# A change to a kernel

A Trainium2 kernel in Tile. Each change is traced through the code before it is run; then its result is given, and at the end why.

## The inputs

From the reference program:

~~~python
kernel_name = 'mk_gnn_resnorm_d4_gnn_r16_f1b5cd'
~~~

The reference program's inputs, by name, type and shape:

~~~text
x: float32 [6250, 160]
src: int32 [100000]
dst: int32 [100000]
edge_attr_16: float32 [100000, 16]
edge_attr_3: float32 [100000, 3]
edge_attr_4: float32 [100000, 4]
edge_attr_64: float32 [100000, 64]
node_vec1: float32 [6250, 1]
L0_gnn_gamma_s: float32 [64]
L0_gnn_beta_s: float32 [64]
L0_gnn_gamma_v: float32 [32]
L0_gnn_Ws_src: float32 [64, 64]
L0_gnn_Wv_src: float32 [32, 32]
L0_gnn_Ws_dst: float32 [64, 64]
L0_gnn_Wv_dst: float32 [32, 32]
L0_gnn_W_rbf: float32 [16, 224]
L0_gnn_W_alpha: float32 [96, 64]
L0_gnn_alpha_dot: float32 [1, 4, 16]
L0_gnn_Ws_val: float32 [96, 64]
L0_gnn_Wv_val: float32 [128, 32]
L0_gnn_Wg: float32 [64, 32]
L0_gnn_w2_ss: float32 [64]
L0_gnn_w2_sv: float32 [64]
L0_gnn_w2_vs: float32 [32]
L0_gnn_w2_vv0: float32 [32]
L0_gnn_w2_vv1: float32 [32]
L0_gnn_Ws_vlin: float32 [96, 64]
L0_gnn_Wv_vlin: float32 [128, 32]
L0_gnn_Wps: float32 [64, 64]
L0_gnn_Wpv: float32 [32, 32]
L1_gnn_W_skip0: float32 [64, 96]
L1_gnn_W_skip1: float32 [32, 32]
L1_gnn_W_nl0: float32 [64, 64]
L1_gnn_W_nl1: float32 [32, 32]
L1_gnn_W_fc1: float32 [64, 64]
L1_gnn_W_fc2: float32 [64, 224]
L1_gnn_W_out_s: float32 [96, 96]
L1_gnn_W_out_v: float32 [128, 32]
L2_gnn_Wfc1: float32 [16, 64]
L2_gnn_Wfc2: float32 [64, 192]
L2_gnn_Wsc0: float32 [64, 64]
L2_gnn_Wsc1: float32 [32, 32]
L2_gnn_Wl1_0: float32 [64, 64]
L2_gnn_Wl1_1: float32 [32, 32]
L2_gnn_Wl2_s: float32 [96, 64]
L2_gnn_Wl2_v: float32 [96, 32]
L2_gnn_Wa: float32 [96, 1]
L3_gnn_lin1_ws: float32 [64, 64]
L3_gnn_lin1_wv: float32 [32, 32]
L3_gnn_fc_w1: float32 [64, 64]
L3_gnn_fc_w2: float32 [64, 224]
L3_gnn_sc_ws: float32 [64, 96]
L3_gnn_sc_wv: float32 [32, 32]
L3_gnn_lin2_ws: float32 [96, 96]
L3_gnn_lin2_wv: float32 [128, 32]
~~~

## The kernel

This version passes the check below. Parts that the changes do not touch are left out, as marked.

~~~python
import math
from contextlib import ExitStack
import concourse.bass as bass
import concourse.tile as tile
from concourse import mybir
from concourse._compat import with_exitstack
from concourse.bass import ds
from concourse.masks import make_identity
F32 = mybir.dt.float32
I32 = mybir.dt.int32
AF = mybir.ActivationFunctionType
ALU = mybir.AluOpType
AX = mybir.AxisListType
PSUM = bass.MemoryType.PSUM
DRAM = bass.MemoryType.DRAM
P = 128
CH = 56
JB = 7
NJ = 4
S, V = 64, 32
# ... lines 21 to 23 left out
GR = 8
WN = 64
WC = 3
WM = 32
# ... lines 28 to 40 left out
def kernel_body(ctx: ExitStack, tc: tile.TileContext, t: dict, out: bass.AP):
    nc = tc.nc
    vec, act, pe, pool = nc.vector, nc.scalar, nc.tensor, nc.gpsimd
# ... lines 44 to 49 left out
    class Grid:
        def __init__(self, n, cut=None):
            self.n, self.cut = n, cut or self
            self.blocks = [(sum(n[:b]), m) for b, m in enumerate(n)]
            self.place = [(b, j) for b, m in enumerate(n) for j in range(m)]
        def parts(self, b):
            j0, m = self.blocks[b]
            return [(j - j0, k, slice(j * P, (j + k) * P)) for j, k in self.cut.blocks if j0 <= j < j0 + m]
# ... lines 58 to 67 left out
    NCH = NIT * CH
# ... lines 69 to 71 left out
    NW0 = -(-NCH // WC)
    NBLK0 = NP // WM
    def late_at(b):
        j0, m = blocks[b]
        c = NCH if b == len(blocks) - 1 else min(NCH, -(-(j0 + m) * P * NCH // NP) + 2 * WC)
        return (c - 1) // (2 * WC) + LAG
    def ahead():
# ... lines 79 to 95 left out
        for b, (j0, m) in enumerate(lead.blocks):
# ... lines 97 to 101 left out
            for k, x in enumerate(("root", "invert", "scale", "save")):
# ... lines 103 to 113 left out
    before = const.tile([P, P], F32, name="before")
# ... lines 115 to 180 left out
    with tc.tile_pool(name="prep", bufs=1) as prep:
# ... lines 182 to 215 left out
        with tc.tile_pool(name="prep_ps", bufs=2, space=PSUM) as ps, tc.tile_pool(name="prep_sb", bufs=3) as sb:
            for c in range(0, NCH, P):
# ... lines 218 to 221 left out
                act.copy(yt[0:m, :], pt[0:m, :])
# ... lines 223 to 235 left out
    with tc.tile_pool(name="win", bufs=1) as sb, tc.tile_pool(name="winp", bufs=1, space=PSUM) as ps:
# ... lines 237 to 247 left out
        one = sb.tile([1, P], F32, name="one")
        vec.memset(one, 1.0)
        def first_nodes(o, b0, bad, n):
            fb = sb.tile([1, NCH], F32, name="fb")[:, 0:n]
            vec.tensor_scalar(fb, b0, -1.0, float(NP), ALU.mult, ALU.add)
            vec.tensor_mul(fb, fb, bad)
            vec.tensor_add(o, fb, b0)
# ... lines 255 to 265 left out
        pe.matmul(pb, one, fb2, start=True, stop=True)
# ... lines 267 to 269 left out
        for h in range(2):
            q = slice(h * WN, (h + 1) * WN)
# ... lines 272 to 294 left out
        def highest(b0, n, K):
            hi = [sb.tile([1, NCH], F32, name=f"hi{i}")[:, 0:n] for i in range(2)]
            vec.memset(hi[0][:, 0:K], -FAR)
            vec.tensor_copy(hi[0][:, K:], b0[:, 0 : n - K])
            step, i = K, 0
            while step < n:
                vec.tensor_copy(hi[1 - i][:, 0:step], hi[i][:, 0:step])
                vec.tensor_tensor(hi[1 - i][:, step:], hi[i][:, step:], hi[i][:, 0 : n - step], ALU.max)
                step, i = step * 2, 1 - i
# ... lines 304 to 323 left out
        b0 = bad[:, 0, 0:NW0]
        vec.tensor_copy(d, di.rearrange("p a c -> p (a c)"))
        vec.tensor_copy(b0, d[0:1, 0:NCH:WC])
        hi = highest(b0, NW0, tab_n[2])
        vec.tensor_sub(bad[:, 1, 0:NW0], b0, hi)
        vec.tensor_scalar(bad[:, 1, 0:NW0], bad[:, 1, 0:NW0], float(WM), None, ALU.is_lt)
        pw = spread(bad, NW0)
        for h in range(4):
            pool.iota(li[h * WM : (h + 1) * WM, :], pattern=[[0, 1]], base=0, channel_multiplier=1)
        vec.tensor_copy(lane0, li)
        first_nodes(win0B, b0, bad[:, 1, 0:NW0], NW0)
        bd = sb.tile([P, NCH], F32, name="bd")
        vec.tensor_copy(bd[:, 0:NW0], pw[:, 1, 0:NW0])
        nb = sb.tile([P, NCH], F32, name="nb")
        for q in range(WC):
            m = -(-(NCH - q) // WC)
            dq = d[:, q:NCH:WC]
            bq, sq = nb[:, 0:m], r[:, 0:m]
            vec.tensor_sub(bq, dq, pw[:, 0, 0:m])
            vec.tensor_scalar(sq, bq, 0.0, None, ALU.is_lt)
            vec.tensor_scalar(bq, bq, float(WM), None, ALU.is_ge)
            vec.tensor_add(bq, bq, sq)
            vec.tensor_tensor(a[:, q:NCH:WC], bq, bd[:, 0:m], ALU.max)
        early = sb.tile([P, 1], F32, name="early")
        for b, (j0, m) in enumerate(blocks):
            c = min(NCH, (late_at(b) - LAG + 1) * 2 * WC)
            nxt = min(NCH, (late_at(b + 1) - LAG + 1) * 2 * WC) if b + 1 < len(blocks) else NCH
            if c < nxt:
                pool.memset(nb[:, c:nxt], float((j0 + m) * P))
        pool.memset(nb[:, 0 : min(NCH, (late_at(0) - LAG + 1) * 2 * WC)], 0.0)
        vec.tensor_tensor(r, d, nb, ALU.is_lt)
# ... lines 355 to 359 left out
        b0 = bad[:, 0, :]
        d = sb.tile([P, NCH], F32, name="d")
        vec.tensor_copy(d, di.rearrange("p a c -> p (a c)"))
        vec.tensor_copy(b0, d[0:1, :])
        hi = highest(b0, NCH, tab_n[0])
        vec.tensor_sub(bad[:, 1, :], b0, hi)
        vec.tensor_scalar(bad[:, 1, :], bad[:, 1, :], float(WM0), None, ALU.is_lt)
        pw = spread(bad, NCH)
        first_nodes(win0A, b0, bad[:, 1, :], NCH)
# ... lines 369 to 382 left out
        nb = sb.tile([P, NCH], F32, name="nb")
        vec.tensor_scalar(nb, pw[:, 0, 0:NCH], bf[:, 0:1], None, ALU.add)
        far = sb.tile([P, NCH], F32, name="far")
        vec.tensor_scalar(far, bd, -FAR, None, ALU.mult)
        vec.tensor_add(nb, nb, far)
        for g in range(4):
            q = slice(32 * g, 32 * g + 32)
            vec.tensor_copy(win0F[q, :], nb[q, g // 2 : NCH : 2])
        nb = sb.tile([P, NCH], F32, name="nb")
        vec.tensor_sub(nb, d, pw[:, 0, 0:NCH])
        vec.tensor_scalar(r, nb, 0.0, None, ALU.is_lt)
        vec.tensor_scalar(nb, nb, float(WM0), None, ALU.is_ge)
        vec.tensor_add(nb, nb, r)
        vec.tensor_tensor(a, nb, bd, ALU.max)
# ... lines 397 to 423 left out
        def __init__(self, ps, shared=0, name="nodes", grid=None):
# ... lines 425 to 431 left out
    def turned(sb, ps, x, name):
# ... lines 433 to 436 left out
        act.copy(xt, pt)
        return xt
    class Post:
# ... lines 440 to 444 left out
        def load(self, b):
            x = self.at["x", b] = self.sb.tile([P, NJ, F], F32, name="x", bufs=3 if self.lean else 5)
            for at, k_, q_ in self.grid.parts(b):
# ... lines 448 to 467 left out
        def save(self, b):
            for at, k_, q_ in self.grid.parts(b):
# ... lines 470 to 474 left out
    class Sums(Post):
# ... lines 476 to 478 left out
        def load(self, b):
            super().load(b)
            l, (j0, m) = self.l, self.grid.blocks[b]
            for k in range(tab_n[l]):
                for q, x in enumerate(tabs[l][k]):
                    n, w = x.shape[0], x.shape[2]
                    o = self.sb.tile([P, n, NJ * w], F32, name=f"tb{q}", bufs=2 if self.lean else {1: 9, 2: 6, 3: 6}[l])
                    for at, k_, q_ in self.grid.parts(b):
# ... lines 487 to 491 left out
            for at, k_, q_ in self.grid.parts(b):
                nc.sync.dma_start(sk[:, at : at + k_, :], by_part(skip[l][q_, :]))
            self.at["sk", b] = sk
        def begin(self, i):
# ... lines 496 to 504 left out
            for at, i, m in {2: [(288, slice(0, 1), 161), (0, slice(1, 4), 96)], 3: [(0, slice(0, 4), 160)]}[l]:
# ... lines 506 to 509 left out
        def turn(self, i):
# ... lines 511 to 521 left out
            for k0 in range(0, n, 4):
# ... lines 523 to 525 left out
                for k, (lo, m, *_) in enumerate(part):
                    m = P if k < full else m
                    pe.transpose(pt[0:m, k, :], xs[:, lo : lo + m], ident)
                act.copy(xt[:, k0 : k0 + full, :], pt[:, 0:full, :])
                if full < len(part):
                    m = part[-1][1]
                    act.copy(xt[0:m, k0 + full, :], pt[0:m, full, :])
        def out(self, i):
# ... lines 534 to 539 left out
            for k, (lo, m, m_w, at, first, last) in enumerate(self.w):
# ... lines 541 to 571 left out
    class Heads(Post):
        def __init__(self, sb, ps, w):
            super().__init__(sb, ps, w, 0)
        def load(self, b):
            j0, m = self.grid.blocks[b]
            q = slice(j0 * P, (j0 + m) * P)
# ... lines 578 to 619 left out
        def out(self, i):
# ... lines 621 to 630 left out
            act.copy(self.y(b)[:, j, :], po[:, 0:F])
# ... lines 632 to 680 left out
    class Pre0:
# ... lines 682 to 687 left out
        def out(self, i):
# ... lines 689 to 696 left out
            act.copy(self.at["f", b][:, :, j, :], po)
        def store(self, b):
            j0, m = self.grid.blocks[b]
            f = self.at.pop(("f", b))
            for k in range(2):
                for at, k_, q_ in self.grid.parts(b):
                    nc.sync.dma_start(by_part(feat[k][q_, :]), f[:, k, at : at + k_, :])
    class Pre:
# ... lines 705 to 710 left out
        def out(self, i):
# ... lines 712 to 729 left out
            for o, p_ in pairs:
                if l == 1:
                    act.copy(o, p_)
                else:
                    act.activation(o, p_, AF.Copy, scale=A[:, i : i + 1])
        def store(self, b):
            l, (j0, m) = self.l, self.grid.blocks[b]
            f, k = self.at.pop(("f", b))
            for at, k_, q_ in self.grid.parts(b):
# ... lines 739 to 749 left out
    def node_phase(post, pre):
# ... lines 751 to 753 left out
        with tc.manual_schedule():
            for b in range(2):
                post.load(b)
            for i in range(J + D + 2):
# ... lines 758 to 769 left out
                for b, (j0, m) in enumerate(grid.blocks):
# ... lines 771 to 775 left out
    class Woven:
        def __init__(self, post, pre):
            self.ops = {}
            for b, (j0, m) in enumerate(blocks):
# ... lines 780 to 783 left out
                for j in range(m):
                    for k, f in enumerate((post.begin, post.turn, post.out)):
# ... lines 786 to 790 left out
                for j in range(m):
                    for k, f in enumerate((pre.turn, pre.out)):
# ... lines 793 to 797 left out
        def step(self, s):
# ... lines 799 to 806 left out
            tp[:, :, 0:P].rearrange("p g (k c) -> p g k c", k=2), bc(fs, 2, 2), w[:, :, 0:P].rearrange("p g (k c) -> p g k c", k=2)
        )
        yield vec.tensor_mul(vb[:, :, :, 0:V], fv, wv(128))
        d = sb.tile([P, G, 3, V], F32, name="u_d", bufs=1)
        yield vec.tensor_mul(d, fv, bc(sh[:, :, 0:3], 3, V))
        yield vec.tensor_add(d[:, :, 0, :], d[:, :, 0, :], d[:, :, 1, :])
        yield vec.tensor_mul(
            tp[:, :, 320:384].rearrange("p g (i c) -> p g i c", i=2), d[:, :, 0:3:2, :], bc(w[:, :, 160:192], 2, 2)
        )
        q = sb.tile([P, G, 3, V], F32, name="u_q", bufs=1)
        yield vec.tensor_mul(q, fv, wv(192))
        e = sb.tile([P, G, 3, V], F32, name="u_e", bufs=1)
        yield vec.tensor_mul(d[:, :, 0:2, :], q[:, :, 1:3, :], bc(sh[:, :, 2:4], 3, V))
        vec.tensor_mul(d[:, :, 2, :], q[:, :, 0, :], bc(sh[:, :, 1], 2, V))
        yield vec.tensor_mul(e[:, :, 0, :], q[:, :, 2, :], bc(sh[:, :, 1], 2, V))
        yield vec.tensor_mul(e[:, :, 1:3, :], q[:, :, 0:2, :], bc(sh[:, :, 2:4], 3, V))
        yield vec.tensor_sub(vb[:, :, :, V : 2 * V], d, e)
    def gather(o, table, idx):
        pool.indirect_dma_start(
            out=o,
            out_offset=None,
            in_=table,
            in_offset=bass.IndirectOffsetOnAxis(ap=idx, axis=0),
        )
    def scatter_rows4(sb_, tables, first, x, op):
        at = 0
        for tab in tables:
            for i in range(tab.shape[0]):
                idx = first
                if i:
                    idx = sb_.tile([WM, 1], I32, name="idx")
                    vec.tensor_scalar(idx, first, i * NROWS, None, ALU.add)
                pool.indirect_dma_start(
                    out=tab.rearrange("i n w -> (i n) w"),
                    out_offset=bass.IndirectOffsetOnAxis(ap=idx, axis=0),
                    in_=x[at : at + WM, 0 : tab.shape[2]],
                    in_offset=None,
                    compute_op=op,
                )
                at += WM
    class Pair23:
        BLOCKS = {
            2: (10, [[(5, 1, 5)], [(0, 1, 3)], [(1, 1, 3)], [(1, 1, 2), (4, 1, 1)]]),
            3: (13, [[(8, 1, 5)], [(2, 1, 5)], [(0, 1, 5)], [(1, 1, 3), (5, 2, 2)]]),
        }
        def __init__(self, l, w, sb, ps, ns, gi, rel, y, e_at, rows, prs, os):
            self.l, self.w, self.sb, self.ps, self.ns = l, w, sb, ps, ns
            self.gi, self.rel, self.y, self.e_at, self.rows, self.prs, self.os = gi, rel, y, e_at, rows, prs, os
            self.n = sum(ns)
            self.mate, self.paired = None, False
            self.halves = [h for h in range(2) if ns[h]]
        def edges(self):
            nin, m = self.w["nin"], WC * P
            if self.mate:
                self.e = self.mate.e2[:, 1]
                return
            e = self.e2 = self.sb.tile([2 * nin, 2, m], F32, name="e", bufs=3)
            self.e = e[:, 0]
            for h in self.halves:
                q = slice(h * nin, (h + 1) * nin)
                if self.paired:
                    x = self.e_at(0, 4 * WC).rearrange("i (s h c) -> i s h c", s=2, h=2)
                    nc.sync.dma_start(e[q], x[:, :, h, :])
                else:
                    nc.sync.dma_start(e[q, 0, 0 : self.ns[h] * P], self.e_at(h * WC, self.ns[h]))
        def bases(self):
            _, self.base = nc.values_load_multi_w_load_instructions(
                self.rows, engines=(mybir.EngineType.SP,), min_val=0, max_val=NP
            )
        def load(self):
            self.f = self.sb.tile([P, 2 * WC, F], F32, name="f", bufs=3)
            for c in range(self.n):
                yield gather(self.f[:, c, :], feat[self.l + 1][:, :], self.gi[:, c : c + 1])
        def hidden(self):
            w, m = self.w, self.ns[0] * P
            ph = self.ps.tile([P, 512], F32, name="ph", bufs=1)
            lo = self.ns[1] * P
            for q, k in ((slice(0, lo), 2 * w["nin"]), (slice(lo, m), w["nin"])):
                if q.start < q.stop:
                    pe.matmul(ph[:, q], w["w1"][0:k, :], self.e[0:k, q], start=True, stop=True)
# ... lines 887 to 901 stand in the diff
            oy4 = oy.rearrange("p c (i m) -> p c i m", i=4)[:, 0:n]
            eq = (bc(self.rel, 2, WM), bc(iota_n[:, 0:WM], 1, n), ALU.is_equal)
            if self.l == 2:
                vec.tensor_tensor(oy4[:, :, 0, :], *eq)
                vec.tensor_mul(oy4[:, :, 1:4, :], bc(oy4[:, :, 0, :], 2, 3), bc(self.y[:, :, 1:4], 3, WM))
            else:
                on = self.sb.tile([P, 2 * WC, WM], F32, name="on", bufs=2)
                vec.tensor_tensor(on[:, 0:n], *eq)
                vec.tensor_mul(oy4, bc(on[:, 0:n], 2, 4), bc(self.y, 3, WM))
        def products(self):
            l, n = self.l, self.n
            self.pr = next(self.prs)
            pr = self.pr[:, 0:n]
            f, ww = self.f[:, 0:n], self.ww[:, 0:n]
            fs, fv = f[:, :, 0:S], f[:, :, S:F].rearrange("p g (i c) -> p g i c", i=3)
            lo = 8 if l == 3 else 5
            pb = pr[:, :, 0 : (lo + 5) * V].rearrange("p g (b c) -> p g b c", c=V)
            wy = ww
            if l == 2:
                wy = self.sb.tile([P, 2 * WC, 96], F32, name="wy", bufs=1)[:, 0:n]
                vec.tensor_mul(wy, ww[:, :, 0:96], bc(self.y[:, :, 0], 2, 96))
            def pairs(b0, b1, y, w):
                vec.tensor_mul(pb[:, :, b0 : b1 + 1 : b1 - b0, :], fv[:, :, 0:3:2, :], bc(w, 2, 2))
                vec.tensor_mul(pb[:, :, y, :], fv[:, :, 1, :], w)
            if l == 3:
                vec.tensor_mul(pr[:, :, 2 * V : 4 * V], fs, ww[:, :, 96:160])
                pairs(6, 7, 0, ww[:, :, 160:192])
                pairs(1, 4, 5, ww[:, :, 192:224])
            else:
                vec.tensor_mul(pr[:, :, V : 3 * V], fs, ww[:, :, 96:160])
                pairs(0, 4, 3, ww[:, :, 160:192])
            vec.tensor_mul(pr[:, :, lo * V : (lo + 2) * V], fs, wy[:, :, 0:S])
# ... lines 934 to 957 stand in the diff
        def add_to(self, h):
            scatter_rows4(self.sb, tabs[self.l][h], self.rows[h], self.o[h], ALU.add)
    def edge_loop23(l, w, res, nodes):
        ft = {2: "es16T", 3: "ef64T"}[l]
        def rotating(sb, k):
            nb = Pair23.BLOCKS[l][0]
            ts = [sb.tile([P, 2 * WC, nb * V + (l == 2)], F32, name=f"pr{i}") for i in range(k)]
            if l == 2:
                for x in ts:
                    vec.memset(x[:, :, nb * V : nb * V + 1], 1.0)
            while True:
                yield from ts
        def rows_of(sb, k):
            ts = [sb.tile([P, 161 if l == 2 else 160], F32, name=f"o{i}") for i in range(k)]
            if l == 2:
                for x in ts:
                    vec.memset(x, 0.0)
            while True:
                yield from ts
        with ExitStack() as c0:
            sb = c0.enter_context(tc.tile_pool(name=f"sb{l}", bufs=1))
            ps = c0.enter_context(tc.tile_pool(name=f"ps{l}", bufs=1, space=PSUM))
            nsb = c0.enter_context(tc.tile_pool(name=f"nodes_in{l}", bufs=2))
            woven = Woven(*nodes(nsb, Banks(ps, 2)))
            prs = rotating(sb, 3)
            os = rows_of(sb, 8)
            xs = []
            NPAIR = -(-NW0 // 2)
            with tc.manual_schedule():
                for s in range(max(NPAIR + LAG, woven.n)):
                    if s < NPAIR:
                        c0 = s * 2 * WC
                        ns = [max(0, min(WC, NCH - c0 - h * WC)) for h in range(2)]
                        q = slice(c0, c0 + sum(ns))
                        def e_at(c, n, c0=c0):
                            return t[ft][:, (c0 + c) * P : (c0 + c + n) * P]
                        rows = win0B[:, 2 * s : 2 * s + 2]
                        x = Pair23(l, w, sb, ps, ns, res["src"][:, q], res["rel"][:, q], res["y"][:, q, 0:4], e_at, rows, prs, os)
                        if s % 2 and xs[s - 1].paired:
                            x.mate = xs[s - 1]
                        x.paired = c0 + 4 * WC <= NCH
                        xs.append(x)
                    x0, x1, x2, x3, _, x5, x6 = (xs[s - k] if 0 <= s - k < NPAIR else None for k in range(7))
                    load = x1.load() if x1 else iter(())
                    if x6:
                        x6.bases()
                        x6.write(0)
                    if x0:
                        x0.edges()
                    for _ in range(3):
                        next(load, None)
                    if x5:
                        x5.sums(0)
                    if x2:
                        x2.hidden()
                    if x5 and 1 in x5.halves:
                        x5.sums(1)
                    if x3:
                        x3.places()
                        x3.weights()
                        x3.products()
                    if x6 and 1 in x6.halves:
                        x6.write(1)
                    for _ in load:
                        pass
                    woven.step(s)
        with ExitStack() as c1:
            n = nc.values_load(todo0[0:1, 0:1], min_val=0, max_val=NIT)
            it = c1.enter_context(tc.For_i(0, n, 1))
            c2 = c1.enter_context(ExitStack())
            io = c2.enter_context(tc.tile_pool(name=f"late{l}", bufs=1))
            rows = ds(it * P, P)
            far = io.tile([P, CH], F32, name="far")
            nc.sync.dma_start(far, late0e[rows, :])
            si = io.tile([P, CH], I32, name="si")
            nc.sync.dma_start(si, t["src_col"][rows, :])
            y = io.tile([P, CH, 4], F32, name="y")
            nc.sync.dma_start(y, t["ea5"][rows, :].rearrange("p (c i) -> p c i", i=5)[:, :, 0:4])
            at = io.tile([P, 1], F32, name="at")
            vec.tensor_copy(at, lane0)
# ... lines 1038 to 1045 left out
            ri = sb.tile([WM, 1], I32, name="ri")
            vec.tensor_copy(ri, at[0:WM, :])
            vec.tensor_scalar(at, at, float(WM), None, ALU.add)
            for c0 in range(0, CH, 2 * WC):
                ns = [max(0, min(WC, CH - c0 - h * WC)) for h in range(2)]
                q = slice(c0, c0 + sum(ns))
                def e_at(c, n, c0=c0):
                    return t[ft][:, ds(it * (CH * P) + (c0 + c) * P, n * P)]
                x = Pair23(l, w, sb, ps, ns, si[:, q], rel[:, q], y[:, q, :], e_at, [ri, ri], prs, os)
# ... lines 1055 to 1069 left out
    class Group1:
# ... lines 1071 to 1075 left out
        def load(self):
# ... lines 1077 to 1081 left out
            if self.rel is None:
                self.dn = sb.tile([P, H * P], I32, name="dn", bufs=2)
                for h in range(2):
                    q = slice(h * WN, (h + 1) * WN)
# ... lines 1086 to 1099 left out
        def masks(self):
            sb, H = self.sb, GR // 2
            self.same = sb.tile([P, GR, P], F32, name="same", bufs=5)
# ... lines 1103 to 1106 left out
            else:
                on = sb.tile([P, H, 2, WN], F32, name="on", bufs=1)
# ... lines 1109 to 1115 left out
                act.copy(self.ot, pt)
            m = sb.tile([P, GR, P], F32, name="earlier", bufs=1)
# ... lines 1118 to 1120 left out
            r = sb.tile([P, GR], F32, name="row", bufs=1)
# ... lines 1122 to 1124 left out
        def hidden(self):
            ph = self.ps.tile([P, 512], F32, name="ph", bufs=1)
            pe.matmul(ph, self.w["w1"], self.e, start=True, stop=True)
            self.hid = self.sb.tile([P, 512], F32, name="hid", bufs=2)
            act.activation(self.hid, ph, AF.Relu)
        def features(self, c):
            if c == 0:
                self.fw = self.sb.tile([P, GR, F + 224], F32, name="fw", bufs=2)
            H, w2 = GR // 2, self.w["w2"]
            pf = [self.ps.tile([P, 512], F32, name="pf", bufs=2)[:, 0 : F + 224] for h in range(2)]
            for h in range(2):
                q = slice(h * S, (h + 1) * S)
                pe.matmul(pf[h][:, F:], self.hid[q, c * P : (c + 1) * P], w2[q, :], start=True, stop=True)
            for h in range(2):
                q = slice(h * WN, (h + 1) * WN)
                pe.matmul(pf[h][:, 0:F], self.ot[q, c * P : (c + 1) * P], self.xw[q, :], start=True, stop=True)
            for h in range(2):
                act.copy(self.fw[:, h * H + c, :], pf[h])
# ... lines 1143 to 1145 left out
        def turn(self, c):
# ... lines 1147 to 1150 left out
            act.copy(self.xts[c], pt)
# ... lines 1152 to 1159 left out
        def directed(self, p):
# ... lines 1161 to 1163 left out
            act.copy(lv[:, 0], z[:, :, 96:192])
            vec.tensor_mul(t_, bc(z[:, :, 192:224], 2, 3), bc(self.sh[:, 2 * p : 2 * p + 2, 0:3], 3, V))
            vec.tensor_add(lv[:, 1], t_.rearrange("p c i v -> p c (i v)"), z[:, :, 0:96])
        def sums(self, p):
# ... lines 1168 to 1173 left out
            act.copy(o, po[:, :, 0:192])
# ... lines 1175 to 1183 left out
    def edge_loop1(w, res, nodes):
        H = GR // 2
        tables = [x[0][0] for x in tabs[1]]
        with ExitStack() as c0:
# ... lines 1188 to 1208 left out
            with tc.manual_schedule():
                for u in range(min(AHEAD), 0):
                    ahead(u)
                for st in range(NG + 5):
                    if st < NG:
                        g = st
                        s = slice(g * GR, (g + 1) * GR)
# ... lines 1216 to 1262 left out
        with ExitStack() as c2:
# ... lines 1264 to 1277 left out
            at = io.tile([P, 1], F32, name="at")
# ... lines 1279 to 1289 left out
            for g in range(CH // GR):
                s = slice(g * GR, (g + 1) * GR)
# ... lines 1292 to 1310 left out
    class Window0:
        def __init__(self, w, sb, ps, n, k, radial, dst, gi, y, yc, ids, node_idx, rows, tps):
# ... lines 1313 to 1317 left out
            self.t, self.z, self.pa = {}, {}, {}
            self.f = self.xt = self.th = self.q = self.val = self.a = self.pz = self.po = None
            self.groups = [(g, c) for g, c in enumerate(ORDER0) if c < n]
# ... lines 1321 to 1332 left out
            self.on = self.sb.tile([P, 2, P], F32, name="on", bufs=3)
# ... lines 1334 to 1339 left out
        def ends(self):
            self.wf = self.ps.tile([P, WC0, 512], F32, name="wf", bufs=1)
            for g, c in self.groups:
                q = slice(32 * g, 32 * g + WM0)
                pe.matmul(self.wf[:, c, 0:F], self.on[q, c // 2, :], self.fw[q, :], start=True, stop=True)
        def weights(self):
            for g, c in self.groups:
                q = slice(32 * g, 32 * g + 32)
# ... lines 1348 to 1354 left out
        def product1(self, piece):
# ... lines 1356 to 1359 left out
            if piece == 0:
                vec.tensor_mul(o[:, :, 0:2, 0:S], bc(f[:, :, 0:S], 2, 2), w[:, :, 0:128].rearrange("p c (b k) -> p c b k", k=S))
            elif piece == 1:
                vec.tensor_mul(o[:, :, :, 96:P], fv, bc(w[:, :, 128:160], 2, 3))
            elif piece == 2:
# ... lines 1365 to 1381 left out
        def turned(self, c):
            if self.xt is None:
                self.xt = self.sb.tile([P, 3, WC0, P], F32, name="xt", bufs=2)
            act.copy(self.xt[:, :, c, :], self.t[c][:, 0 : 3 * P].rearrange("p (k e) -> p k e", k=3))
# ... lines 1386 to 1429 left out
        def channels(self):
            n, e = self.n, self.np * P
            self.cp = pt = self.bank()[:, 0:e]
            for h in range(2):
                q = slice(h * S, (h + 1) * S)
# ... lines 1435 to 1447 left out
            row = self.row = sb.tile([P, 2, HW], F32, name="row", bufs=6)
# ... lines 1449 to 1477 left out
            self.py = self.sb.tile([P, WC0, 4, S], F32, name="py", bufs=2)
            p = self.pe[:, 0 : n * S].rearrange("p (c m) -> p c m", m=S)
            vec.tensor_mul(self.py[:, 0:n], bc(p, 2, 4), bc(self.y, 3, S))
        def sums(self, p):
            self.pa[p] = pa = self.bank()
            for h in range(2):
                c = 2 * p + h
                py = self.py[:, c].rearrange("p i m -> p (i m)")
                pe.matmul(pa[:, h * 256 : (h + 1) * 256], self.val[:, c, 0:P], py, start=True, stop=True)
        def summed(self, p):
            if self.a is None:
                self.a = self.sb.tile([P, 2, 2, 8, 32], F32, name="a", bufs=2)
            act.copy(self.a[:, p], self.pa[p].rearrange("p (h k m) -> p h k m", h=2, k=8))
# ... lines 1491 to 1498 left out
        def summed_z(self):
# ... lines 1500 to 1502 left out
            act.copy(self.az[:, :, 0 : 2 * m], z)
# ... lines 1504 to 1539 left out
    class Radial:
        def __init__(self, sb, yb, parts, m):
            self.sb, self.yb, self.parts, self.m = sb, yb, parts, m
            self.yr = None
        def load(self, k):
            m = self.m
            if k not in self.parts:
# ... lines 1547 to 1550 left out
            e, y = self.parts[k]
# ... lines 1552 to 1554 left out
        def turn(self):
            m, yr, yb = self.m, self.yr, self.y
            for q in [slice(0, P)] if len(self.parts) == 4 else [slice(32 * g, 32 * g + 32) for g in self.parts]:
# ... lines 1558 to 1580 left out
    def edge_loop0(w, res):
        with tc.tile_pool(name="sb0", bufs=1) as sb, tc.tile_pool(name="ps0", bufs=1, space=PSUM) as ps:
# ... lines 1583 to 1614 left out
            def group(s):
# ... lines 1616 to 1619 left out
                return (
                    Radial(sb, yb, {g: (e[:, c::WC0, :], y[:, c::WC0, :]) for g, c in enumerate(ORDER0)}, m),
# ... lines 1622 to 1624 left out
            with tc.manual_schedule():
                for s in range(NST + max(x[0] for x in STEP0)):
                    if s < NST:
                        c0 = s * WC0
                        q = slice(c0, c0 + WC0)
# ... lines 1630 to 1644 left out
        with ExitStack() as c2:
# ... lines 1646 to 1669 left out
            tps, yb = rotating(sb, 1), with_ones(sb, 1, 1)
            flat = tabs[0][0][0].rearrange("i n w -> (i n) w")
            for c in range(CH):
                e = t["es16T"][:, ds(it * (CH * P) + c * P, P)].rearrange("i (c p) -> i c p", p=P)
                yrow = y_rows[ds(it * CH + c, 1), :].rearrange("(o c) p -> o c p", o=1)
                radial = Radial(sb, yb, {g: (e, yrow) for g, k in enumerate(ORDER0) if k < 2}, 1)
                dst = late0[ds(it * CH + c, 1), :].rearrange("(o c) p -> o c p", o=1)
                x = Window0(
                    w, sb, ps, 2, 0, radial, Ends(sb, [dst, dst], 1), [si[:, c : c + 1]] * 2, y[:, c, :, 0:4],
                    y[:, c, :, 1:6], ids, gi, None, tps,
                )
                old = sb.tile([P, HW], F32, name="old")
                gather(old, flat, gh)
                for name in (
                    "edges 0", "edges 1", "nodes", "radial_load", "radial_turn", "ends_load", "masks", "others", "ends",
                    "weights", "features", "dots", "dot 1", "dot 2", "product1 0", "product1 1", "product1 2", "product1 3",
                    "turn 0", "turned 0", "linear 0", "tanh 0", "directed 0", "turn 1", "turned 1", "linear 1", "tanh 1",
                    "directed 1", "crossed", "joined 0", "joined 1", "gates", "values", "gated", "channels", "leak", "leaky",
                    "scores", "largest", "negated", "exps", "denominators", "by_edge", "weighted", "sums 0", "summed 0",
                    "sums_z 0", "summed_z", "outputs 0", "even", "odd",
                ):
                    name, *arg = name.split()
                    arg = [old] if name in ("largest", "exps", "odd") else [int(k) for k in arg]
                    getattr(x, name)(*arg)
                pool.indirect_dma_start(
                    out=flat,
                    out_offset=bass.IndirectOffsetOnAxis(ap=gh, axis=0),
                    in_=x.row[:, 0, :],
                    in_offset=None,
                    compute_op=ALU.bypass,
                )
    def resident(wp):
        si = wp.tile([P, NIT, CH], I32, name="r_src")
        nc.sync.dma_start(si, t["src_col"].rearrange("(a p) c -> p a c", p=P))
        sf = wp.tile([P, NCH], F32, name="r_srcf")
        vec.tensor_copy(sf, si.rearrange("p a c -> p (a c)"))
        di = wp.tile([P, NIT, CH], I32, name="r_dst")
        nc.sync.dma_start(di, t["dst_col"].rearrange("(a p) c -> p a c", p=P))
        rel = wp.tile([P, NCH], F32, name="r_rel")
        vec.tensor_copy(rel, di.rearrange("p a c -> p (a c)"))
        fi = wp.tile([1, NW0], F32, name="r_first")
        vec.tensor_copy(fi, rel[0:1, 0:NCH:WC])
        one = wp.tile([1, P], F32, name="r_one")
        vec.memset(one, 1.0)
        with tc.tile_pool(name="r_ps", bufs=1, space=PSUM) as ps:
            pb = ps.tile([P, NW0], F32, name="r_pb")
            pe.matmul(pb, one, fi, start=True, stop=True)
            for q in range(WC):
                r = rel[:, q:NCH:WC]
                vec.tensor_sub(r, r, pb[:, 0 : r.shape[-1]])
        y = wp.tile([P, NCH, 4], F32, name="r_y")
        with tc.tile_pool(name="r_sb", bufs=1) as sb:
            y5 = sb.tile([P, NIT, CH * 5], F32, name="r_y5")
            nc.sync.dma_start(y5, t["ea5"].rearrange("(a p) m -> p a m", p=P))
            act.copy(y, y5.rearrange("p a (c i) -> p (a c) i", i=5)[:, :, 0:4])
            nc.sync.dma_start(y_l1.rearrange("(a p) m -> p a m", p=P), y.rearrange("p (a c) i -> p a (c i)", a=NIT))
        return {
            "src": si.rearrange("p a c -> p (a c)"),
            "srcf": sf,
            "rel": rel,
            "y": y,
        }
    res = resident(ctx.enter_context(tc.tile_pool(name="resident", bufs=1)))
    def edge_weights(wp, l):
        n = f"L{l}_gnn_"
        w1, w2 = {1: ("W_fc1", "W_fc2"), 2: ("Wfc1", "Wfc2"), 3: ("fc_w1", "fc_w2")}[l]
        nin, wn = (16, 192) if l == 2 else (64, 224)
        a = wp.tile([2 * nin, P], F32, name="w1")
        vec.memset(a, 0.0)
        b = wp.tile([P, wn], F32, name="w2")
        for h in range(2):
            q = slice(h * S, (h + 1) * S)
            nc.sync.dma_start(a[h * nin : (h + 1) * nin, q], t[n + w1])
            if l == 1:
                nc.sync.dma_start(b[q, :], t[n + w2])
            else:
                for to, lo, m in ((0, 0, S), (S, 128, V), (96, S, S), (160, 160, wn - 160)):
                    nc.sync.dma_start(b[q, to : to + m], t[n + w2][:, lo : lo + m])
        if l != 1:
            vec.tensor_scalar(b, b, 0.125, None, ALU.mult)
# ... lines 1750 to 1763 stand in the diff
                ("l1", P, [(0, 0, ws[0:S, :]), (S, 96, wv[0:S, :])]),
                ("l2", S, [(0, 0, wv[S:P, :]), (S, V, wv[S:P, :])]),
                ("l3", 160, [(0, 0, wv[S:P, :]), (S, V, ws[S:96, :]), (96, V, ws[S:96, :])]),
            ):
                w[k] = wp.tile([P, m], F32, name=k)
                vec.memset(w[k], 0.0)
                for row, at, x in parts:
                    nc.sync.dma_start(w[k][row : row + x.shape[0], at : at + x.shape[1]], x)
                vec.tensor_scalar(w[k], w[k], 1.0 / 32.0, None, ALU.mult)
        return w
    def out_weights(wp, l):
        n = f"L{l}_gnn_"
        if l == 2:
            ws, wv, cols, vat, r = t[n + "Wl2_s"], t[n + "Wl2_v"], F + 1, S, 1.0 / math.sqrt(96.0)
        else:
            ws, wv, cols, vat, r = t[n + "lin2_ws"], t[n + "lin2_wv"], 192, 96, None
        rows = 448 if l == 2 else 640
        nk = -(-rows // P)
        big = wp.tile([P, nk, cols], F32, name="big")
        vec.memset(big, 0.0)
        def put(row, src, lo, scale=None):
            m, c = src.shape
            while m:
                k, p = row // P, row % P
                q = min(m, P - p)
                at = big[p : p + q, k, lo : lo + c]
                nc.sync.dma_start(at, src[0:q, :])
                if scale is not None:
                    vec.tensor_scalar(at, at, scale, None, ALU.mult)
                src, row, m = src[q:, :], row + q, m - q
        def scalars(row, a, b):
            put(row, ws[a:b, :], 0)
            if l == 2:
                put(row, t[n + "Wa"][a:b, :], F)
        def vectors(row, a, b, i, sign=1.0):
            put(row, wv[a:b, :], vat + i * V, None if sign == 1.0 else sign)
        lo = 288 if l == 2 else 0
        scalars(lo, 0, S)
        for i in range(3):
            vectors(lo + S + i * V, S, 96, i)
        if l == 2:
            for i, (s_, d_) in enumerate(((32, 0), (96, 160), (192, 256))):
                vectors(s_, 0, S, i)
                scalars(d_, S, 96)
            vec.tensor_scalar(big, big, r, None, ALU.mult)
        else:
            for i, (s_, d_, c_) in enumerate(
                ((160, 288, {1: 256, 2: 224}), (384, 320, {0: 352, 2: 448}), (512, 608, {0: 480, 1: 576}))
            ):
                vectors(s_, 0, S, i)
                scalars(d_, S, 96)
                for j, at in c_.items():
                    vectors(at, 96, P, 3 - i - j, -1.0 if (j - i) % 3 == 1 else 1.0)
            vec.tensor_scalar(big[:, :, 0:96], big[:, :, 0:96], 0.25 / math.sqrt(96.0), None, ALU.mult)
            vec.tensor_scalar(big[:, :, 96:192], big[:, :, 96:192], 0.25 / math.sqrt(128.0), None, ALU.mult)
        return [(k * P, min(P, rows - k * P), big[0 : min(P, rows - k * P), k, :], 0, k == 0, k == nk - 1) for k in range(nk)]
    def node_weights(wp, l, tag=""):
        s8, s32 = 0.125, 1.0 / math.sqrt(32.0)
        fs, fv, ks, kv, a, b = {
            1: ("L1_gnn_W_nl0", "L1_gnn_W_nl1", "L1_gnn_W_skip0", "L1_gnn_W_skip1", 1.0, 1.0),
            2: ("L2_gnn_Wl1_0", "L2_gnn_Wl1_1", "L2_gnn_Wsc0", "L2_gnn_Wsc1", s8, s32),
            3: ("L3_gnn_lin1_ws", "L3_gnn_lin1_wv", "L3_gnn_sc_ws", "L3_gnn_sc_wv", s8, s32),
        }[l]
        ss = skip_w[l] - 3 * V
        s_ = wp.tile([P, ss + S], F32, name="w_s" + tag)
        vec.memset(s_, 0.0)
        nc.sync.dma_start(s_[0:S, 0:ss], t[ks])
        nc.sync.dma_start(s_[0:S, ss:], t[fs])
        v_ = wp.tile([P, 6 * V], F32, name="w_v" + tag)
        vec.memset(v_, 0.0)
        for h, x in enumerate((fv, kv)):
            for i in range(3):
                q = slice((i + 1) * V, (i + 2) * V)
                nc.sync.dma_start(v_[q, h * 3 * V + i * V : h * 3 * V + (i + 1) * V], t[x])
        if l != 1:
            vec.tensor_scalar(s_, s_, a, None, ALU.mult)
            vec.tensor_scalar(v_, v_, b, None, ALU.mult)
        return {"s": s_, "v": v_}
    def weights1(wp):
        pv = wp.tile([P, 3 * V], F32, name="wpv")
# ... lines 1844 to 1858 left out
    wp1 = c1.enter_context(tc.tile_pool(name="w1", bufs=1))
    with ExitStack() as c0:
        wp = c0.enter_context(tc.tile_pool(name="w0", bufs=1))
        with tc.tile_pool(name="nodes0", bufs=2) as sb, tc.tile_pool(name="nodes0p", bufs=2, space=PSUM) as ps:
# ... lines 1863 to 1888 left out
            for k in range(3):
                q = slice(k * V, (k + 1) * V)
# ... lines 1891 to 1898 left out
            act.copy(wvt, pt[0:S, 0, 0:96])
            po = ps.get("pf", 2)[:, 0 : 2 * F].rearrange("p (k f) -> p k f", k=2)
            pe.matmul(po[0:96, 0, 0:V], wvt, wg, start=True, stop=True)
            act.copy(m[0:96, S:96], po[0:96, 0, 0:V])
# ... lines 1903 to 1925 left out
            for h in range(2):
                q = slice(h * S, (h + 1) * S)
# ... lines 1928 to 1952 left out
            q = slice(0, S)
# ... lines 1954 to 1959 left out
            for j in range(2):
                q = slice(S + j * V, S + (j + 1) * V)
# ... lines 1962 to 1965 left out
            for i, (k, src, kind, scale) in vectors(2).items():
                q = slice(i * V, (i + 1) * V)
# ... lines 1968 to 1972 left out
            act.copy(yc[:, :, 0:3], res["y"][:, :, 1:4])
            act.copy(yc[:, :, 3:5], res["y"][:, :, 1:3])
# ... lines 1975 to 1978 left out
        w1 = weights1(wp1)
        edge_loop0(we, res)
    edge_loop1(w1["e"], res, lambda sb, ps: (post := Heads(sb, ps, w1), Pre(sb, ps, 1, w1["n"], post)))
    c1.close()
    with tc.tile_pool(name="w2", bufs=1) as wp:
# ... lines 1984 to 1989 left out
        wo, wn = out_weights(wp, 2), node_weights(wp, 3, "n")
        edge_loop23(2, we, res, lambda sb, ps: (post := Sums(sb, ps, wo, 2), Pre(sb, ps, 3, wn, post)))
    with tc.tile_pool(name="w3", bufs=1) as wp:
# ... lines 1993 to 2048 left out
~~~

## The check

Each version is built for the chip and then run in the instruction-level simulator with its race detector on. The run must end, and the outputs must be finite and agree with the reference within bounds. A version can fail by a data race, a semaphore race, a deadlock, NaN or inf, wrong values, a read of memory that it has not written, or a refusal by the build. The simulator fills memory that was never written with NaN and refuses most reads of bytes that still belong to an earlier tile. Tile gives a tile its slot at its first write; tiles of one tag take their slots in the order in which the code first writes them, while other ready work may be reordered; a deadlock over slots is found when the kernel is built.

## Change 1, to the kernel above

~~~diff
--- before.py
+++ after.py
@@ -887,15 +887,16 @@
             self.hid = self.sb.tile([P, WC * P], F32, name="hid", bufs=2)
             act.activation(self.hid[:, 0:m], ph[:, 0:m], AF.Silu, scale=w["hs"])
         def weights(self):
-            w, w_z = self.w["w2"], self.w["w2z"]
+            w = self.w["w2"]
             wn = w.shape[-1]
-            self.ww = self.ps.tile([P, 2 * WC, 256], F32, name="ww", bufs=1)
-            for q in (0, WC + 1, 1, WC + 2, 2, WC):
-                h, c = q // WC, q % WC
-                if c < self.ns[h]:
-                    k = slice(0, P) if q in (2, WC) else slice(h * S, (h + 1) * S)
-                    m = w_z[:, h, :] if q in (2, WC) else w[k, :]
-                    pe.matmul(self.ww[:, q, 0:wn], self.hid[k, c * P : (c + 1) * P], m, start=True, stop=True)
+            self.ww = self.ps.tile([P, 2 * WC + 2, 256], F32, name="ww", bufs=1)[:, 1 : 2 * WC + 1, :]
+            for c in range(WC):
+                for h in range(2):
+                    if c < self.ns[h]:
+                        k = slice(h * S, (h + 1) * S)
+                        pe.matmul(
+                            self.ww[:, h * WC + c, 0:wn], self.hid[k, c * P : (c + 1) * P], w[k, :], start=True, stop=True
+                        )
         def places(self):
             n = self.n
             self.oy = oy = self.sb.tile([P, 2 * WC, P], F32, name="oy", bufs=3)
@@ -934,24 +935,33 @@
             vec.tensor_mul(pb[:, :, lo + 2 : lo + 5, :], fv, bc(wy[:, :, S:96], 2, 3))
         def sums(self, h):
             nb, parts = self.BLOCKS[self.l]
-            m = nb * V + (self.l == 2)
-            pa = self.ps.tile([P, 512], F32, name="pa", bufs=2)
+            if h == 0:
+                self.pa = self.ps.tile([P, 2, 256], F32, name="pa", bufs=1)
+            pa = self.pa[:, h, :]
             for c in range(self.ns[h]):
                 q = h * WC + c
-                pe.matmul(pa[:, 0:m], self.oy[:, q, :], self.pr[:, q, 0:m], start=c == 0, stop=c == self.ns[h] - 1)
+                at = [0] * 4
+                for piece in range(2):
+                    for i, ps_ in enumerate(parts):
+                        if piece < len(ps_):
+                            r = slice(i * WM, (i + 1) * WM)
+                            b0, step, k = ps_[piece]
+                            e = k * V + (self.l == 2 and i == 0)
+                            o, x = pa[r, at[i] : at[i] + e], self.pr[:, q, b0 * V : b0 * V + e]
+                            if step > 1:
+                                x = self.pr[:, q, 0 : nb * V].rearrange("p (b c) -> p b c", c=V)
+                                x = x[:, b0 : b0 + (k - 1) * step + 1 : step, :]
+                                o = o.rearrange("p (b c) -> p b c", c=V)
+                            pe.matmul(o, self.oy[:, q, r], x, start=c + piece == 0, stop=c == self.ns[h] - 1 and piece == len(ps_) - 1)
+                            at[i] += e
             if h == 0:
                 self.o = [None] * 2
             o = self.o[h] = next(self.os)
-            for i, ps_ in enumerate(parts):
-                q, at = slice(i * WM, (i + 1) * WM), 0
-                for b0, step, k in ps_:
-                    e = k * V + (self.l == 2 and i == 0)
-                    if step == 1:
-                        act.copy(o[q, at : at + e], pa[q, b0 * V : b0 * V + e])
-                    else:
-                        x = pa[q, 0 : nb * V].rearrange("p (b c) -> p b c", c=V)
-                        act.copy(o[q, at : at + e].rearrange("p (b c) -> p b c", c=V), x[:, b0 : b0 + (k - 1) * step + 1 : step, :])
-                    at += k * V
+            if self.l == 3:
+                act.copy(o, pa[:, 0:160])
+            else:
+                act.copy(o[:, 0:96], pa[:, 0:96])
+                act.copy(o[0:WM, 96:161], pa[0:WM, 96:161])
         def write(self, h):
             tab = tabs[self.l][h][0]
             nc.sync.dma_start(tab[:, ds(self.base[h], WM), :], self.o[h])
@@ -1750,14 +1760,7 @@
         vec.tensor_scalar(b[:, 160:192], b[:, 160:192], R3, None, ALU.mult)
         if l != 2:
             vec.tensor_scalar(b[:, 192:224], b[:, 192:224], R2, None, ALU.mult)
-        bz = None
-        if l != 1:
-            bz = wp.tile([P, 2, wn], F32, name="w2z")
-            vec.memset(bz, 0.0)
-            for h in range(2):
-                q = slice(h * S, (h + 1) * S)
-                vec.tensor_copy(bz[q, h, :], b[q, :])
-        w = {"w1": a, "w2": b, "w2z": bz, "nin": nin, "hs": {1: 1.0, 2: 0.25, 3: 0.125}[l]}
+        w = {"w1": a, "w2": b, "nin": nin, "hs": {1: 1.0, 2: 0.25, 3: 0.125}[l]}
         if l == 1:
             ws, wv = t[n + "W_out_s"], t[n + "W_out_v"]
             for k, m, parts in (
~~~

### Trace

1. The diff, hunk by hunk.
- Hunk 1, `weights`: drops `w_z`. PSUM tag `ww` grows from [P, 6, 256] to [P, 8, 256] and is viewed at slots 1 to 6. All six matmuls become 64-row matmuls, in the order c outer, h inner.
- Hunk 2, `sums`: tag `pa` goes from [P, 512] with bufs=2, one per half, to one [P, 2, 256] tile with bufs=1 for both halves. One 128-column matmul per chunk becomes one 32-column matmul per quadrant and piece. The copies into `o` become one (l=3) or two (l=2).
- Hunk 3, `edge_weights`: removes tile `w2z`, its memset, its two copies and its dict key.

2. PSUM space. A slot of 256 fp32 is 1024 bytes, half a bank. Old: `ph` 1 bank, `ww` 6 KiB = 3 banks, `pa` 2 × 1 bank, total 6. New: `ph` 1, `ww` 8 KiB = 4 banks, `pa` 2 × 256 × 4 = 2048 bytes = 1 bank, total 6. The node work takes its banks through `Banks(ps, 2)`, whose body is left out and which the diff does not touch. The pool demand is the same as before.

3. Row tiles in `weights`. Can two row tiles write one bank? The Trainium skill page "PSUM — Partial Sum Buffer" states that different row tiles may not access one bank at the same time, and that software must keep them apart. View index q = h·3 + c is tile slot q+1, in bank (q+1)//2.
- h=0 (hid rows 0:64): q = 0, 1, 2, slots 1, 2, 3, banks 0, 1, 1.
- h=1 (hid rows 64:128): q = 3, 4, 5, slots 4, 5, 6, banks 2, 2, 3.
No bank holds both halves. The old layout put q=2 and q=3 in bank 1 and used full-row matmuls with `w2z` there. The slice `[:, 1 : 2 * WC + 1, :]` moves the half boundary onto the bank boundary, which closes the question.

4. Values and operands in `weights`. `bz[q, h, :]` held `b[q, :]` with zeros elsewhere, so the old full-row product equals `hid[k]` against `w[k, :]`. Both operands start at partition 0 or 64. Each output is at most 224 columns inside one slot, with start and stop both set, so clearing a neighbour's bits loses no sum. With `lo = ns[1]*P`, the h=1 matmuls read `hid[64:128, 0:lo]`, inside the 0:m that the Silu wrote. `products` reads `ww[:, 0:n]`; since ns[1] > 0 implies ns[0] = 3, views 0..n-1 are all written. Slots 0 and 7 are never read.

5. `sums`, columns for l=3, one chunk. Piece 0: quadrant 0 writes 0:160 from pr 256:416; quadrant 1 0:160 from 64:224; quadrant 2 0:160 from 0:160; quadrant 3 0:96 from 32:128. Piece 1: quadrant 3 writes 96:160 from blocks 5:8:2 = 5 and 7, shape [32, 2, 32] against [128, 2, 32]. These match the old copies. All 128 × 160 elements are written before `act.copy(o, pa[:, 0:160])`.

6. Columns for l=2. Quadrant 0: e = 161, pr 160:321, whose last column is the ones column at 320; `pr` is 321 wide. Quadrant 1: 0:96 from 0:96. Quadrant 2: 0:96 from 32:128. Quadrant 3: 0:64 from 32:96, then 64:96 from 128:160. `at[i] += e` differs from the old `at += k * V` only for i=0, which has one piece. The copies read `pa[:, 0:96]` and `pa[0:WM, 96:161]`, both written. The rest of `o` keeps the zeros of `rows_of`. The start column 161 ≤ 256 stays inside the half.

7. Written-bits within one half. `start=c + piece == 0` parses as (c + piece) == 0. The same PSUM page states that a start clears the bits of the whole bank on the quadrants the matmul writes, and that a matmul without start overwrites where the bit is clear and adds where it is set.
- c=0, piece 0: four starts, each 32 partitions, each clearing only its own quadrant.
- c=0, piece 1: quadrant 3 without start, on columns whose bits the quadrant 3 start just cleared, so it overwrites stale data.
- c=1, 2: every matmul adds.
At the last c, quadrant 3 piece 0 has no stop and piece 1 has; the page gives the last flag no effect on the bits. For ns[h] = 1 only the c=0 trip runs, with the same result. This is the idiom of one start per bank × quadrant with disjoint columns.

8. Two halves in one bank. Half 0 is bytes 0:1024, half 1 bytes 1024:2048. The h=1 starts clear half 0's bits. The Trainium skill page "TensorE: Matmul & The Clock Gate" states that matmuls start and end in program order, and in the main loop `x5.sums(0)` precedes `x5.sums(1)`, so half 0 is complete. Its data survives, since only bits clear. Does the ScalarE copy of half 0 overlap the h=1 matmuls in that bank? Both access the one tile `self.pa`, and Tile serialises same-bank pairs of two engines within a tensor, so the h=1 matmuls wait for the copy. That costs time only.

9. Matmul tiling in `sums`. The operands `oy[:, q, r]` and `x` span all 128 rows, a single row tile. Outputs start at 0, 32, 64, 96, which the TensorE page lists as legal column positions, and different column tiles may share a bank. `oy` columns i·32:(i+1)·32 are written by `places` as `oy4[:, :, i, :]`.

10. Slots with `pa` bufs=1. In step s the TensorE order is sums(0), hidden, sums(1), weights. The ScalarE order is copy 0, Silu, copy 1. sums(1) waits for copy 0, which waits only for sums(0). The next step's sums(0) waits for copy 1, issued earlier on ScalarE and dependent on sums(1) and on an older `write` of the same `o`. Every wait points backward in program order, so there is no cycle. A pair with halves [0] releases `pa` after copy 0. The call order in the late loop is left out; `self.o = [None] * 2` at h == 0 already forces sums(0) first.

11. Hunk 3. The only printed reader of `"w2z"` was `weights`. The removed memset and copies touched only `bz` and read `b`; the matmuls still depend on the last scale of `b`.

12. Weighing. No printed line gives a fault. Bank count is unchanged, the row tiles are separated, and the columns match the old copies. The riskiest new access is the start-less piece-1 matmul of quadrant 3 in a bank shared by both halves, closed by `start=c + piece == 0` on that quadrant's piece 0 and by the disjoint `at[i]` columns. A builder check on the uneven start and stop flags remains a residual risk. The forecast is a pass.

Verdict before the run: it passes the check (chance of passing: 77 in 100).

### Result

The version passed the check. It also gave the right result on a Trainium2 chip.

## Why change 1 passed

A near version failed with a data race:

~~~text
PsumBankConflict: PSUM bank conflict (core 0): PE WRITE(ww_86031) and the earlier PE WRITE(ww_86031) both use PSUM bank 2, partitions 0-31, and nothing orders them: the earlier instruction is PE instruction #27128 and engine PE is only synchronized with PE instructions through #27125. PSUM collision: two Tensor Engine matmuls from different row tiles (stationary operands at SBUF partitions 64 and 0, tiling mode 64x128) write the same PSUM bank quadrant (partitions 0-127 and 0-127) without ordering. The PE array runs different row tiles of one tiling mode concurrently; on trn2 this is NRT error 1004 (PSUM_COLLISION) at 4 or more fp32 columns per matmul and silently wrong sums at 1-2 columns.
[cut]
~~~

From that version to this one:

~~~diff
--- before.py
+++ after.py
@@ -890,5 +890,5 @@
             w = self.w["w2"]
             wn = w.shape[-1]
-            self.ww = self.ps.tile([P, 2 * WC, 256], F32, name="ww", bufs=1)
+            self.ww = self.ps.tile([P, 2 * WC + 2, 256], F32, name="ww", bufs=1)[:, 1 : 2 * WC + 1, :]
             for c in range(WC):
                 for h in range(2):
@@ -936,5 +936,7 @@
         def sums(self, h):
             nb, parts = self.BLOCKS[self.l]
-            pa = self.ps.tile([P, 512], F32, name="pa", bufs=2)
+            if h == 0:
+                self.pa = self.ps.tile([P, 2, 256], F32, name="pa", bufs=1)
+            pa = self.pa[:, h, :]
             for c in range(self.ns[h]):
                 q = h * WC + c
@@ -951,5 +953,5 @@
                                 x = x[:, b0 : b0 + (k - 1) * step + 1 : step, :]
                                 o = o.rearrange("p (b c) -> p b c", c=V)
-                            pe.matmul(o, self.oy[:, q, r], x, start=c == 0, stop=c == self.ns[h] - 1)
+                            pe.matmul(o, self.oy[:, q, r], x, start=c + piece == 0, stop=c == self.ns[h] - 1 and piece == len(ps_) - 1)
                             at[i] += e
             if h == 0:
~~~

The riskiest place is `weights`. With `w2z` gone, all six matmuls are 64-row matmuls from partition 0 (h=0) or 64 (h=1). The deciding rule is stated by the Trainium skill page "PSUM — Partial Sum Buffer" and by the message: different row tiles of one tiling mode run concurrently and may not write one bank quadrant unordered.

A slot is 256 fp32, 1024 bytes, half a bank. In the near version `ww` is `[P, 2 * WC, 256]`, so q=2 (h=0) and q=3 (h=1) share its second bank. The message reports two writes to `ww_86031` in bank 2, stationary operands at partitions 64 and 0. The issue order is q = 0, 3, 1, 4, 2, 5. The earlier instruction is #27128 and the engine is synchronized through #27125. The only cross-half pair in one bank is q=3 and q=2, which the code issues in that order.

The view `[:, 1 : 2 * WC + 1, :]` of eight slots puts h=0 in the tile's banks 0, 1, 1 and h=1 in banks 2, 2, 3. The extra bank comes from `pa`, cut from two banks to one. The kernel before the change shared that bank too, but issued q=2 and q=3 as 128-row matmuls with `w_z`. The chip run gave the right result.

The trace in hindsight. Step 3 decided it: slots 1 to 3 in banks 0, 1, 1 and slots 4 to 6 in banks 2, 2, 3 recount correctly, and the near version fails without that shift. Two statements of the trace are false, and neither changes the outcome. Step 6 calls 161 a start column; it is the end of quadrant 0's columns 0:161. Step 10 says copy 0 waits only for sums(0); like copy 1, it also waits for the older `write` of the same `o`, a wait that points backward too. Step 2 rested on the left-out body of `Banks`, and step 10 on the left-out call order of the late loop. The pass settles the doubt of step 12 on the uneven start and stop flags. No run shown here tests the near version's `start=c == 0` on piece 1 alone.

To carry over. When full-row matmuls into one PSUM tile become 64-row matmuls from different start partitions, compute the bank of every output slot and check that no bank quadrant receives unordered writes from two row tiles of one tiling mode; if the tile is padded to separate them, recount the pool's banks.
